# A change to a kernel

A Trainium2 kernel in raw Bass for eight cores. Each change is traced through the code before it is run; then its result is given, and at the end why.

## The inputs

From the reference program:

~~~python
kernel_name = 'mk_xattn_ffn_d4_seqx_r8_328d9b'
~~~

The reference program's inputs, by name, type and shape, before any split over the cores:

~~~text
x: float32 [32, 64, 128]
ctx_1024: float32 [32, 64, 128]
mask_BxS2_if0: int32 [32, 64]
L0_xattn_Wq: float32 [128, 128]
L0_xattn_bq: float32 [128]
L0_xattn_Wk: float32 [128, 128]
L0_xattn_bk: float32 [128]
L0_xattn_Wv: float32 [128, 128]
L0_xattn_bv: float32 [128]
L0_xattn_Wo: float32 [128, 128]
L0_xattn_bo: float32 [128]
L0_ffn_U1: float32 [128, 32]
L0_ffn_V1: float32 [32, 512]
L0_ffn_b1: float32 [512]
L0_ffn_U2: float32 [512, 32]
L0_ffn_V2: float32 [32, 128]
L0_ffn_b2: float32 [128]
L1_xattn_W_ih: float32 [512, 256]
L1_xattn_W_hh: float32 [512, 128]
L1_xattn_b_ih: float32 [512]
L1_xattn_b_hh: float32 [512]
L1_xattn_Wq: float32 [128, 128]
L1_xattn_Wout: float32 [128, 256]
L1_xattn_b_out: float32 [128]
L1_ffn_up: float32 [8, 256, 128]
L1_ffn_gate: float32 [8, 256, 128]
L1_ffn_down: float32 [8, 128, 256]
L1_ffn_router: float32 [8, 128]
L1_ffn_w_up_s: float32 [256, 128]
L1_ffn_w_gate_s: float32 [256, 128]
L1_ffn_w_down_s: float32 [128, 256]
L2_xattn_igate_kernel: float32 [384, 4]
L2_xattn_igate_bias: float32 [4]
L2_xattn_fgate_kernel: float32 [384, 4]
L2_xattn_fgate_bias: float32 [4]
L2_xattn_outnorm_scale: float32 [128]
L2_ffn_w1: float32 [512, 128]
L2_ffn_conv_w: float32 [512, 1, 3]
L2_ffn_conv_b: float32 [512]
L2_ffn_w2: float32 [128, 512]
L3_xattn_Wk: float32 [128, 128]
L3_xattn_bk: float32 [128]
L3_xattn_Wv: float32 [128, 128]
L3_xattn_bv: float32 [128]
L3_xattn_Wq: float32 [128, 128]
L3_xattn_bq: float32 [128]
L3_xattn_Woff: float32 [80, 128]
L3_xattn_boff: float32 [80]
L3_xattn_Wo: float32 [128, 128]
L3_xattn_bo: float32 [128]
L3_ffn_Wr: float32 [128, 8]
L3_ffn_rb: float32 [8]
L3_ffn_W1: float32 [8, 128, 256]
L3_ffn_W2: float32 [8, 256, 128]
L3_ffn_W3: float32 [8, 128, 256]
L3_ffn_Ws1: float32 [128, 256]
L3_ffn_Ws2: float32 [256, 128]
L3_ffn_Ws3: float32 [128, 256]
~~~

## The kernel

This version passes the check below. Parts that the changes do not touch are left out, as marked.

~~~python
import itertools
import math
import numpy as np
import concourse.bass as bass
import concourse.mybir as mybir
from concourse.bass_utils import run_bass_kernel_spmd
from contextlib import ExitStack
F32 = mybir.dt.float32
BF16 = mybir.dt.bfloat16
I32 = mybir.dt.int32
ALU = mybir.AluOpType
ACT = mybir.ActivationFunctionType
# ... lines 13 to 64 left out
def build(nc, w, mask, out):
    ctx = ExitStack()
    with ctx:
# ... lines 68 to 71 left out
        ps = ctx.enter_context(nc.psum_tensor("ps", [128, 8, 512], F32))
        v, loaded = {}, {}
        tiles = {}
        for pack, parts in PACKS.items():
            tiles[pack] = sb("pack_" + pack, [128, sum(c for _, _, c in parts)])
# ... lines 77 to 113 left out
        LNB = 3
        ln_q, ln_r = sb("ln_q", [128, TOK]), sb("ln_r", [128, TOK])
        ln_centred, ln_squared, ln_var, ln_std, ln_done = [sem("ln_" + s) for s in ("centred", "squared", "var", "std", "done")]
        def ln_index(c, which):
            if (c, which) == (0, 4):
                return 12
            if (c, which) == (1, 0):
                return 11
            return 7 + 5 * c + which
        def ln_tensor(pe, h, n, src, cols, centre="centre", mean="mean", alone=False):
            nc.tensor.matmul(ps[:, LNB, 0:cols], v[centre], src, start=True, stop=True).then_inc(ln_centred, 1)
# ... lines 125 to 127 left out
            nc.tensor.matmul(ps[:, LNB, 256:256 + cols], v[mean], ln_q[:, 0:cols], start=True, stop=True).wait_op(ln_squared, n + 1, GE).then_inc(ln_var, 1)
# ... lines 129 to 132 left out
        ln_log, ln_logs = sem("ln_log"), itertools.count(1)
        table_of = sb("table_of", [128, 16])
        tables = itertools.count()
# ... lines 136 to 138 left out
        def ln_scalar(act, h, n, cols, eps, early=False):
# ... lines 140 to 142 left out
            nc.scalar.activation(ln_q[:, 0:cols], ps[:, LNB, 0:cols], ACT.Square).wait_op(ln_centred, n + 1, GE).then_inc(ln_squared, 1)
            yield h + 1
            r = ln_r[:, 0:cols]
            nc.scalar.activation(r, ps[:, LNB, 256:256 + cols], ACT.Ln, bias=eps[:, :]).wait_op(ln_var, n + 1, GE).then_inc(ln_log, 1)
            nc.scalar.activation(r, r, ACT.Exp, scale=-0.5).wait_op(ln_log, next(ln_logs), GE).then_inc(ln_std, 1)
        def ln_vector(dve, n, cols, dst):
            shape = list(dst.shape)
            c, r = ps[:, LNB, 0:cols], ln_r[:, 0:cols]
            if len(shape) == 3:
                c, r = [a.rearrange("p (a b) -> p a b", a=shape[1]) for a in (c, r)]
            nc.vector.tensor_tensor(dst, c, r, ALU.mult).wait_op(ln_std, n + 1, GE).then_inc(ln_done, 1)
# ... lines 154 to 157 left out
        def lnc_index(n):
            return n - 3 if n < ln_index(0, 4) else 8
        def lnc_bank(n):
            return LNB if n < ln_index(0, 4) else 0
# ... lines 162 to 182 left out
        def lnc_vector(dve, u, n, cols, dst, eps, groups=1):
# ... lines 184 to 192 left out
            nc.vector.tensor_tensor(dst, c, r, ALU.mult).wait_op(lnc_copied, lnc_index(n) + 1, GE).then_inc(ln_done, 1)
# ... lines 194 to 207 left out
        def drain(work):
            for _ in work:
# ... lines 210 to 228 left out
        a1_q8, a1_k8, a1_v8t = [early(GRP, R * 4) for _ in range(3)]
# ... lines 230 to 263 left out
        def a1_scores(pe, h):
            if h == 0:
                pe.wait_ge(a1_proj_copied, 2)
            else:
                pe.wait_ge(a1_rest_copied, A1_NEXT if h == 1 else A1_NEXT + A1_LAST)
                pe.wait_ge(ln_done, 3 if h == 1 else 5)
# ... lines 270 to 390 left out
        def f2_tensor(pe, u, part):
# ... lines 392 to 395 left out
            nc.tensor.matmul(ps[0:RANK, 7, 0:n].rearrange("p (b t) -> p b t", b=B), v["u1"], xn_bt[:, :, t0:t1], start=True,
                             stop=True).wait_op(ln_done, 2 * part + 2, GE).then_inc(f2_p_ready, 1)
# ... lines 398 to 482 left out
        def early_norm(part, which):
            at = EARLY["ln", part, which]
            return {0: at, "v": EARLY["var", part, which], 1: EARLY["done", part, which]}
        def first_tensor(pe):
# ... lines 487 to 497 left out
            for which in (1, 2):
                pe.wait_ge(x_done, done(0, which))
                yield from ln_tensor(pe, 0, which, x_bt[:, :, t0:t1], B * (t1 - t0))
                if which == 1:
# ... lines 502 to 529 left out
        def early_tensor(pe):
            u = EARLY
            for part in (1, 2):
# ... lines 533 to 546 left out
                for which in (1, 2):
                    yield u["ln", part, which]
                    pe.wait_ge(x_done, done(part, which))
                    yield from lnc_tensor(pe, early_norm(part, which), 2 * part + which, x_bt[:, :, t0:t1], B * (t1 - t0))
                    if which == 1:
# ... lines 552 to 608 left out
        l_fill16 = sb("l_fill16", [128, 384], BF16)
# ... lines 610 to 624 left out
        (l_setup, l_scaled, l_pre_ready, l_pre_copied, l_gates_ready, l_tanh_ready, l_uv_ready, l_cell_ready, l_ct_ready, l_tc_ready, l_h_ready, l_scored, l_hp_ready,
         l_max_ready, l_exp_ready, l_pt_ready, l_sum_ready, l_rcp_ready, l_ctx_ready, l_y_ready, l_attn_ready, l_ch_ready, l_zeroed) = [sem("l_" + s) for s in (
             "setup", "scaled", "pre_ready", "pre_copied", "gates_ready", "tanh_ready", "uv_ready", "cell_ready", "ct_ready", "tc_ready", "h_ready", "scored", "hp_ready",
             "max_ready", "exp_ready", "pt_ready", "sum_ready", "rcp_ready", "ctx_ready", "y_ready", "attn_ready", "ch_ready", "zeroed")]
        l_o_ready = sem("l_o_ready")
        w_x, w_a, w_h = [v[k].rearrange("p (j n) -> p j n", j=4) for k in ("w_x", "w_a", "w_h")]
        L_SETUP, L_SCALED = 8, 6
        L_TOTAL, FILL, FILL_BEFORE, FILL_AFTER = 72, 384, 4, 3
        def l_gpsimd(pool):
            for t, value in ((l_bias16, 0.0), (l_ones16, 0.0), (l_zero16, 0.0), (l_hm, 0.0), (l_tt, 0.0)):
                full = t[:, :, :] if len(t.shape) == 3 else t[:, :]
                nc.gpsimd.memset(full, value).then_inc(l_setup, 1)
            nc.gpsimd.memset(l_fill16[:, :], 0.0).then_inc(l_setup, 1)
            have(pool, "lstm")
            nc.gpsimd.tensor_copy(l_rowmask[:, :], v["rowmask"]).then_inc(l_setup, 1)
            nc.gpsimd.tensor_copy(l_colmask[:, :], v["colmask"]).then_inc(l_setup, 1)
            gate_of = lambda t, g: t[:, :, 32 * g:32 * g + 32]
            for ap, by in ((gate_of(w_x, 2), 2.0), (gate_of(w_a, 2), 2.0), (w_h[:, :, 0:64], 0.5), (gate_of(w_h, 3), 0.5), (v["wout_h"], 0.5)):
                nc.gpsimd.tensor_scalar(ap, ap, by, None, ALU.mult).then_inc(l_scaled, 1)
            pstep(pool, nc.gpsimd.tensor_tensor(l_bias[:, :], v["b_ih"], v["b_hh"], ALU.add))
            g = l_bias[:, :].rearrange("p (j n) -> p j n", j=4)[:, :, 64:96]
            pstep(pool, nc.gpsimd.tensor_scalar(g, g, 2.0, None, ALU.mult))
            pool.wait_ge(l_setup, L_SETUP)
            for k in range(3):
                row = slice(32 * k, 32 * k + 1)
                pstep(pool, nc.gpsimd.tensor_copy(l_part[:, :], l_bias[:, :]))
                pstep(pool, nc.gpsimd.tensor_copy(l_bias16[row, :], l_part[row, :]))
                ins = nc.gpsimd.memset(l_ones16[row, :], 1.0)
                pstep(pool, ins)
                if k < 2:
                    pstep(pool, nc.gpsimd.tensor_copy(l_rest[:, :], l_part[:, :]))
                    pstep(pool, nc.gpsimd.tensor_tensor(l_bias[:, :], l_bias[:, :], l_rest[:, :], ALU.subtract))
            nc.gpsimd.engine_nop().then_inc(l_scaled, 1)
        def l_pre_tensor(pe):
            have(pe, "lstm")
            nc.tensor.matmul(ps[:, SC, 0:TOK], v["l_wq"], cT, start=True, stop=True).then_inc(l_pre_ready, 1)
            for k in range(2):
                for b in range(B):
                    keys = cT[:, T * b + 32 * k:T * b + 32 * k + 32]
                    mm = nc.tensor.matmul(ps[32 * b:32 * b + 32, GATES[1], cut(k, 128)], keys, v["wout_c"], start=True, stop=True)
            mm.then_inc(l_pre_ready, 1)
        def l_clear_tensor(pe):
            pe.wait_ge(a1_rest_copied, A1_NEXT)
            pe.wait_ge(l_zeroed, 1)
            pe.wait_ge(l_setup, L_SETUP)
            for bank in GATES:
                nc.tensor.matmul(ps[:, bank, 0:288], l_zero16[:, 0:128], l_zero16[:, :], start=True, stop=True)
            nc.tensor.matmul(ps[:, SC, L_TOTAL:L_TOTAL + 1], v["mean"], l_pone[:, :], start=True, stop=True)
        l_pone = sb("l_pone", [128, 1])
        def l_pre_vector(dve):
            nc.vector.memset(l_pone[:, :], 1.0).then_inc(l_zeroed, 1)
            nc.vector.tensor_scalar(l_cq[:, :], ps[:, SC, 0:TOK], 0.5, None, ALU.mult).wait_op(l_pre_ready, 1, GE).then_inc(l_pre_copied, 1)
            nc.vector.tensor_tensor(l_cw[:, :, :], ps[:, GATES[1], 0:256].rearrange("p (a b) -> p a b", a=2), spread(v["b_out"], 1, 2), ALU.add).wait_op(l_pre_ready, 2, GE).then_inc(l_pre_copied, 1)
        score = ps[:, SC, 0:T + 1]
        hpart = [ps[:, bank, 128:256] for bank in GATES]
        ctxt = [ps[:, bank, 256:288] for bank in GATES]
        total = ps[:, SC, L_TOTAL:L_TOTAL + 1]
        def gates_of(t):
            return ps[:, GATES[t % 2], 0:128]
        def l_gates_x(t):
            g = gates_of(t)
            for j in range(4):
                nc.tensor.matmul(g[32 * j:32 * j + B], xn[:, t:TOK:T], w_x[:, j, :], start=True, stop=False)
            for j in range(4):
                mm = nc.tensor.matmul(g[32 * j:32 * j + B], l_ones16[:, :], l_bias16[:, cut(j, 128)], start=False, stop=t == 0)
            return mm
# ... lines 691 to 696 stand in the diff
                for j in range(4):
                    mm = nc.tensor.matmul(g[32 * j:32 * j + B], l_attn[:, t - 1, 0:B], w_a[:, j, :], start=False, stop=True)
                    if j == 0:
                        mm.wait_op(l_attn_ready, t, GE)
                mm.then_inc(l_gates_ready, 1)
            if t + 1 < T:
                l_gates_x(t + 1)
            l_fill(SHORT.get(3 * t, 0) if pending(3 * t) else FILL_BEFORE)
            for j in range(4):
                nc.tensor.matmul(score[32 * j:32 * j + 32], l_rowmask[:, cut(j, 32)], l_colmask[:, :], start=True, stop=False)
            meanwhile(3 * t)
            for j in range(B):
                mm = nc.tensor.matmul(score[32 * j:32 * j + B, 0:T], l_hm[:, cut(j, B)], l_cq[:, cut(j, T)], start=False, stop=True)
                if j == 0:
                    mm.wait_op(l_h_ready, t + 1, GE)
            mm.then_inc(l_scored, 1)
            for b in range(B):
                mm = nc.tensor.matmul(hpart[t % 2][32 * b:32 * b + 32], l_h[:, b:b + 1].broadcast_to([128, 32]), v["wout_h"], start=True, stop=True)
            mm.then_inc(l_hp_ready, 1)
            if t + 1 < T:
                g = gates_of(t + 1)
                for j in range(4):
                    nc.tensor.matmul(g[32 * j:32 * j + B], l_h, w_h[:, j, :], start=False, stop=False)
            meanwhile(3 * t + 1)
            for j in range(4):
                mm = nc.tensor.matmul(total[32 * j:32 * j + B], v["rowsel"], l_sum[:, :], start=True, stop=True)
                if j == 0:
                    mm.wait_op(l_exp_ready, t + 1, GE)
            mm.then_inc(l_sum_ready, 1)
            pe.wait_ge(l_ch_ready, t + 1)
            for k in range(2):
                for j in range(4):
                    mm = nc.tensor.matmul(ctxt[t % 2][32 * j:32 * j + B], l_pt[:, 32 * k:32 * k + B], l_ch[:, k, cut(j, 32)], start=k == 0, stop=k == 1)
                    if k == j == 0:
                        mm.wait_op(l_pt_ready, t + 1, GE)
            mm.then_inc(l_ctx_ready, 1)
            if pending(3 * t + 2):
                meanwhile(3 * t + 2)
                if 3 * t + 2 in SHORT:
                    pe.wait_ge(l_rcp_ready, t + 1)
                    l_fill(SHORT[3 * t + 2])
            else:
                pe.wait_ge(l_rcp_ready, t + 1)
                l_fill(FILL_AFTER)
        def l_step_vector(dve, t, meanwhile):
            nc.vector.scalar_tensor_tensor(l_uv[:, :, :], l_tt[:, 0:2, :], 1.0, l_tt[:, 2:5:2, :], ALU.add, ALU.mult).wait_op(l_tanh_ready, t + 1, GE).then_inc(l_uv_ready, 1)
            nc.vector.scalar_tensor_tensor(l_tt[:, 4, :], l_uv[:, 1, :], 0.5, l_uv[:, 0, :], ALU.mult, ALU.add).wait_op(l_uv_ready, t + 1, GE).then_inc(l_cell_ready, 1)
            nc.vector.transpose(l_ct[:, :], l_tt[:, 4, :]).wait_op(l_cell_ready, t + 1, GE).then_inc(l_ct_ready, 1)
            begin(nc.vector.transpose(l_ot[:, :], l_tt[:, 3, :]).wait_op(l_o_ready, t + 1, GE))
            dve.wait_ge(v_step, counts["v"])
            nc.vector.scalar_tensor_tensor(l_h, l_ot[:, 0:B], 1.0, l_tc[:, :], ALU.add, ALU.mult).wait_op(l_tc_ready, t + 1, GE).then_inc(l_h_ready, 1)
            meanwhile(3 * t)
            nc.vector.tensor_reduce(l_nmax[:, :], score, AX.X, ALU.max, negate=True).wait_op(l_scored, t + 1, GE).then_inc(l_max_ready, 1)
            nc.vector.tensor_tensor(l_ch[:, :, :], l_cw[:, :, :], spread(hpart[t % 2], 1, 2), ALU.add).wait_op(l_hp_ready, t + 1, GE).then_inc(l_ch_ready, 1)
            nc.vector.transpose(l_pt[:, :], l_p[:, 0:T]).wait_op(l_exp_ready, t + 1, GE).then_inc(l_pt_ready, 1)
            nc.vector.reciprocal(l_rcp[:, :], total).wait_op(l_sum_ready, t + 1, GE).then_inc(l_rcp_ready, 1)
            meanwhile(3 * t + 1)
            nc.vector.transpose(l_attn[:, t, :], l_y[:, :]).wait_op(l_y_ready, t + 1, GE).then_inc(l_attn_ready, 1)
            meanwhile(3 * t + 2)
        def l_step_scalar(act, t, meanwhile):
            nc.scalar.activation(l_tt[:, 0:3, :].rearrange("p a b -> p (a b)"), gates_of(t)[:, 0:96], ACT.Tanh, scale=0.5).wait_op(l_gates_ready, t + 1, GE).then_inc(l_tanh_ready, 1)
            nc.scalar.activation(l_tt[:, 3, :], gates_of(t)[:, 96:128], ACT.Tanh, scale=0.5).then_inc(l_o_ready, 1)
            nc.scalar.activation(l_tc[:, :], l_ct[:, 0:B], ACT.Tanh, scale=0.5).wait_op(l_ct_ready, t + 1, GE).then_inc(l_tc_ready, 1)
            meanwhile(3 * t)
            nc.scalar.activation(l_p[:, :], score, ACT.Exp, bias=l_nmax[:, :], accum_out=l_sum[:, :]).wait_op(l_max_ready, t + 1, GE).then_inc(l_exp_ready, 1)
            meanwhile(3 * t + 1)
# ... lines 763 to 780 left out
        LN_MIX8 = ln_index(2, 0)
# ... lines 782 to 799 left out
        def mx_tensor(pe, h, c):
# ... lines 801 to 804 left out
            nln = ln_index(c, 0)
            pe.wait_ge(ln_done, nln + 1)
            for i in range(tiles_):
                mm = nc.tensor.matmul(ps[0:size, LNB, cut(i, E)], mx_xn[:, cut(i, size)], v["router1"], start=True, stop=True)
# ... lines 809 to 813 left out
            def turn():
                pe.wait_ge(mx_weights, n + 1)
                for i in range(tiles_):
                    mm = nc.tensor.matmul(ps[0:E, LNB, 64 + size * i:64 + size * i + size], mx_wtok[0:size, i, 0:E], mx_ident[0:size, 0:size],
                                          start=True, stop=True)
                mm.then_inc(mx_turned, 1)
            def spread_weight(e):
# ... lines 821 to 824 left out
                nc.tensor.matmul(ps[:, LNB, 0:cols], mx_pick[1][:, e, :], mx_wrow[0:E, 0:cols],
# ... lines 826 to 864 left out
        def mx_vector(dve, h, c, route):
# ... lines 866 to 868 left out
            nln = ln_index(c, 0)
            dve.wait_ge(ln_done, nln + 1)
            def weigh(i):
# ... lines 872 to 876 left out
                else:
                    nc.vector.scalar_tensor_tensor(mx_xw[i % 2][:, 0:cols], ps[:, LNB, 0:cols], 0.5, mx_xn[:, 0:cols],
# ... lines 879 to 891 left out
            yield from route(h, dve, ps[0:size, LNB, 0:tiles_ * E].rearrange("p (j e) -> p j e", e=E), tiles_, size, n)
# ... lines 893 to 896 left out
            nc.vector.tensor_copy(mx_wrow[0:E, 0:cols], ps[0:E, LNB, 64:64 + cols]).then_inc(mx_wrow_ready, 1)
# ... lines 898 to 919 left out
        LAST_UP, LAST_SPREAD, LAST_N = (UP_BANK, 0), (LNB, 1), 2
# ... lines 921 to 924 left out
        def m8_tensor(pe):
# ... lines 926 to 928 left out
            pe.wait_ge(ln_done, LN_MIX8 + 1)
            for i in range(PAIRS):
                mm = nc.tensor.matmul(ps[:, LNB, cut(i, E)], mx_xn[:, cut(i, NB)], v["router2"], start=True, stop=True)
# ... lines 932 to 969 left out
            for i in range(PAIRS):
                mm = nc.tensor.matmul(ps[0:rows, LNB, 64 + NB * i:64 + NB * i + NB], mx_wtok[:, i, :], mx_ident[:, :], start=True, stop=True)
# ... lines 972 to 983 left out
        def m8_vector(dve):
            n, cols, rows = 9 * LAST_N, TOK, PICK_PARTS * E
            have(dve, "moe2")
            dve.wait_ge(ln_done, LN_MIX8 + 1)
# ... lines 988 to 1007 left out
            for stage in m8_route(0, dve, ps[:, LNB, 0:PAIRS * E].rearrange("p (j e) -> p j e", e=E), PAIRS, NB, LAST_N):
# ... lines 1009 to 1012 left out
            nc.vector.tensor_copy(mx_wrow[0:rows, 0:cols], ps[0:rows, LNB, 64:64 + cols]).then_inc(mx_wrow_ready, 1)
# ... lines 1014 to 1032 left out
        def ms_tensor(pe, u):
            tiles_, size, _ = mx_sizes(0)
# ... lines 1035 to 1037 left out
            pe.wait_ge(ln_done, ln_index(0, 0) + 1)
            for i in range(tiles_):
                mm = nc.tensor.matmul(ps[0:size, LNB, cut(i, E)], mx_xn[:, cut(i, size)], v["router1"], start=True, stop=True)
# ... lines 1041 to 1059 left out
            def spread_weight(e):
# ... lines 1061 to 1064 left out
                nc.tensor.matmul(ps[:, LNB, 0:cols], mx_pick[1][:, e, :], mx_wrow[0:E, 0:cols], start=True, stop=True).then_inc(mx_spread, 1)
# ... lines 1066 to 1075 left out
            for i in range(tiles_):
                mm = nc.tensor.matmul(ps[0:E, LNB, 64 + size * i:64 + size * i + size], mx_wtok[0:size, i, 0:E], mx_ident[0:size, 0:size], start=True, stop=True)
# ... lines 1078 to 1097 left out
        def ms_vector(dve, u):
            tiles_, size, _ = mx_sizes(0)
            cols = tiles_ * size
            have(dve, "moe1")
            def weigh(i):
                if i >= 2:
                    dve.wait_ge(mx_up_ready, i - 1)
                nc.vector.scalar_tensor_tensor(mx_xw[i % 2][:, 0:cols], ps[:, LNB, 0:cols], 0.5, mx_xn[:, 0:cols], ALU.mult, ALU.mult).wait_op(mx_spread, i, GE).then_inc(mx_xw_ready, 1)
# ... lines 1106 to 1116 left out
            dve.wait_ge(ln_done, ln_index(0, 0) + 1)
            begin(nc.vector.tensor_copy(logits, ps[0:size, LNB, 0:tiles_ * E].rearrange("p (j e) -> p j e", e=E)).wait_op(mx_routed, 1, GE))
# ... lines 1119 to 1126 left out
            nc.vector.tensor_copy(mx_wrow[0:E, 0:cols], ps[0:E, LNB, 64:64 + cols]).wait_op(mx_turned, 1, GE).then_inc(mx_wrow_ready, 1)
# ... lines 1128 to 1142 left out
        def ms_scalar(act, u):
            cols = B * (RANGE_A[0][1] - RANGE_A[0][0])
            yield u["first"]
            nc.scalar.activation(mx_xw[0][:, 0:cols], mx_xn[:, 0:cols], ACT.Copy, scale=0.5).wait_op(ln_done, ln_index(0, 0) + 1, GE).then_inc(mx_xw_ready, 1)
# ... lines 1147 to 1164 left out
        def m8_route(h, dve, logits, tiles_, size, n):
# ... lines 1166 to 1174 left out
            for k, which in enumerate((m_hot1, m_hot2)):
                step(nc.vector.tensor_tensor(here(m_r), here(which), here(m_logits), ALU.mult))
# ... lines 1177 to 1205 left out
        (l5_set, l5_gates, l5_gcopied, l5_abs, l5_logf_ready, l5_run, l5_gf, l5_rows, l5_nm_ready, l5_qk, l5_mb, l5_fmb, l5_log, l5_d, l5_c, l5_sums, l5_en_ready,
# ... lines 1207 to 1221 left out
            pe.wait_ge(l5_set, L5_SET)
            for i in range(PAIRS):
                mm = nc.tensor.matmul(ps[:, 5, cut(i, 2 * NH)], cT[:, cut(i, KEYS)], gw[:, 1, :], start=True, stop=True)
            mm.then_inc(l5_pre, 1)
        def l5_pre_vector(dve):
            have(dve, "mid")
            src = ps[:, 5, 0:PAIRS * 2 * NH].rearrange("p (i n) -> p i n", i=PAIRS)
            begin(nc.vector.tensor_tensor(l5_gpre[:, :, :], src, spread(v["gb"], 1, PAIRS), ALU.add).wait_op(l5_pre, 1, GE))
        SERIES = [2.0 / (2 * k + 1) for k in range(8)]
        l5_z, l5_z2 = [sb("l5_" + k, [128, PAIRS * NH]) for k in ("z", "z2")]
        l5_q = sb("l5_q", [128, 4, PAIRS * NH])
        l5_even, l5_odd = sb("l5_even", [128, 4]), sb("l5_odd", [128, 4])
        l5_z_ready = sem("l5_z_ready")
        l5_squared = sem("l5_squared")
        def l5_log_gpsimd(pool):
            for k in range(4):
                nc.gpsimd.memset(l5_even[:, k:k + 1], SERIES[2 * k]).then_inc(l5_squared, 1)
                nc.gpsimd.memset(l5_odd[:, k:k + 1], SERIES[2 * k + 1]).then_inc(l5_squared, 1)
            n = PAIRS * NH
            z, z2 = l5_z[:, :], l5_z2[:, :]
            pool.wait_ge(l5_squared, 8)
            pool.wait_ge(l5_z_ready, 1)
            pstep(pool, nc.gpsimd.tensor_tensor(z2, z, z, ALU.mult))
            q = l5_q[:, :, :]
            pstep(pool, nc.gpsimd.tensor_tensor(q, spread(l5_odd[:, :], 2, n), spread(z2, 1, 4), ALU.mult))
            nc.gpsimd.tensor_tensor(z2, z2, z2, ALU.mult).then_inc(l5_squared, 1)
            pstep(pool, nc.gpsimd.tensor_tensor(q, q, spread(l5_even[:, :], 2, n), ALU.add))
            pool.wait_ge(l5_squared, 9)
            odd, even = l5_q[:, 1:4:2, :], l5_q[:, 0:4:2, :]
            pstep(pool, nc.gpsimd.tensor_tensor(odd, odd, spread(z2, 1, 2), ALU.mult))
            nc.gpsimd.tensor_tensor(z2, z2, z2, ALU.mult).then_inc(l5_squared, 1)
            pstep(pool, nc.gpsimd.tensor_tensor(even, even, odd, ALU.add))
            pool.wait_ge(l5_squared, 10)
            low, high = l5_q[:, 0, :], l5_q[:, 2, :]
            pstep(pool, nc.gpsimd.tensor_tensor(high, high, z2, ALU.mult))
            least = l5_z2[:, :].rearrange("p (a b) -> p a b", a=PAIRS)
            nc.gpsimd.tensor_scalar(least, l5_gate[:, :, NH:2 * NH], 0.0, None, ALU.min).then_inc(l5_squared, 1)
            pstep(pool, nc.gpsimd.tensor_tensor(low, low, high, ALU.add))
            pstep(pool, nc.gpsimd.tensor_tensor(low, low, z, ALU.mult))
            pool.wait_ge(l5_squared, 11)
            nc.gpsimd.tensor_tensor(l5_logf[:, :, :], least, low.rearrange("p (a b) -> p a b", a=PAIRS), ALU.subtract).then_inc(l5_logf_ready, 1)
        SCORES = ((1, 1, 2, 2, 2, 0, 0), (2, 1, 0, 0, 0, 1, 4))
        def l5_tensor(pe, u, c):
            a0, a1 = RANGE_A[c]
            nq = 2 * (a1 - a0)
            pe.wait_ge(ln_done, ln_index(c, 1) + 1)
            for i in range(PAIRS):
                mm = nc.tensor.matmul(ps[:, 7, cut(i, 2 * NH)], l5_xn[:, cut(i, KEYS)], gw[:, 0, :], start=True, stop=True)
            mm.then_inc(l5_gates, 1)
            heads = iter([(i, h) for i in range(PAIRS) for h in range(NH)])
            def scores(stage):
                for i, h in (next(heads) for _ in range(SCORES[c][stage])):
                    q = l5_xn_bt[:, 2 * i:2 * i + 2, a0:a1]
                    mm = nc.tensor.matmul(ps[:, 4 + i, cut(h, nq)].rearrange("p (b t) -> p b t", b=2), l5_k[:, i, h, :], q, start=True, stop=True)
                    if h == NH - 1:
                        mm.then_inc(l5_qk, 1)
            scores(0)
            yield u["abs"]
            scores(1)
            yield u["series"]
            scores(2)
            yield u["more"]
            scores(3)
            yield u["still"]
            scores(4)
            yield u["run"]
# ... lines 1288 to 1293 stand in the diff
                    mm = nc.tensor.transpose(ps[0:NH, LNB, TOK * k + KEYS * i:TOK * k + KEYS * i + KEYS], src[:, i, :], ident)
            mm.then_inc(l5_rows, 1)
            scores(6)
            nm_bt = l5_nm[:, :].rearrange("p (b t) -> p b t", b=B)
            fm_bt = l5_fm[:, :].rearrange("p (b t) -> p b t", b=B)
            for i in range(PAIRS):
                for h in range(NH):
                    yield u["pick", NH * i + h]
                    if i == h == 0:
                        pe.wait_ge(l5_nm_ready, c + 1)
                    mm = nc.tensor.matmul(ps[:, 6 + i, cut(h, nq)].rearrange("p (b t) -> p b t", b=2), v["pick128"][:, cut(h, 128)], nm_bt[:, 2 * i:2 * i + 2, a0:a1],
                                          start=True, stop=True)
                mm.then_inc(l5_mb, 1)
            yield u["pick", PAIRS * NH]
# ... lines 1308 to 1319 stand in the diff
            cols = PAIRS * nq
            gate = l5_gate
            yield u["gates"]
            nc.vector.tensor_tensor(gate[:, :, :], ps[:, 7, 0:PAIRS * 2 * NH].rearrange("p (a b) -> p a b", a=PAIRS), l5_gpre[:, :, :],
                                    ALU.add).wait_op(l5_gates, c + 1, GE).then_inc(l5_gcopied, 1)
            yield u["series"]
            fa, z, z2 = l5_fa[:, :, :], *[t[:, :].rearrange("p (a b) -> p a b", a=PAIRS) for t in (l5_z, l5_z2)]
            if c == 0:
                begin(nc.vector.tensor_scalar(z2, fa, 2.0, None, ALU.add).wait_op(l5_abs, 2, GE))
                step(nc.vector.reciprocal(z2, z2))
                end(nc.vector.tensor_tensor(z, fa, z2, ALU.mult)).then_inc(l5_z_ready, 1)
            else:
                nc.vector.scalar_tensor_tensor(l5_logf[:, :, :], gate[:, :, NH:2 * NH], 0.0, fa, ALU.min, ALU.subtract).wait_op(l5_abs, 2 + 3, GE).then_inc(l5_logf_ready, 1)
            yield u["run"]
            run = ps[:, 7, 64:64 + PAIRS * NH].rearrange("p (a b) -> p a b", a=PAIRS)
            nc.vector.tensor_tensor(l5_g[:, :, :], gate[:, :, 0:NH], run, ALU.subtract).wait_op(l5_run, c + 1, GE).then_inc(l5_gf, 1)
            nc.vector.tensor_copy(l5_f[:, :, :], run).then_inc(l5_gf, 1)
            yield u["scan"]
            begin(nc.vector.tensor_tensor_scan(l5_nm[:, :], v["reset"], ps[0:NH, LNB, 0:TOK], -BIG, ALU.add, ALU.max).wait_op(l5_rows, c + 1, GE))
            yield u["fm"]
            end(nc.vector.tensor_tensor(l5_fm[:, :], ps[0:NH, LNB, TOK:2 * TOK], l5_nm[:, :], ALU.add)).then_inc(l5_nm_ready, 1)
            causal = v["causal"].rearrange("p (b t) -> p b t", b=2)[:, :, a0:a1]
            for i in range(PAIRS):
                e = l5_e[i][:, :, 0:nq]
                yield u["bias", i]
                begin(nc.vector.tensor_tensor(e, ps[:, 6 + i, 0:NH * nq].rearrange("p (h s) -> p h s", h=NH), spread(l5_g[:, i, :], 2, nq), ALU.add).wait_op(l5_mb, 2 * c + i + 1, GE))
                yield u["causal", i]
                end(nc.vector.tensor_tensor(e.rearrange("p h (b t) -> p h b t", b=2), e.rearrange("p h (b t) -> p h b t", b=2), spread(causal, 1, NH), ALU.min)).then_inc(l5_log, 1)
            for i in range(PAIRS):
                e = l5_e[i][:, :, 0:nq]
                yield u["c", i]
                dve.wait_ge(l5_d, 2 * c + i + 1)
                nc.vector.scalar_tensor_tensor(e, ps[:, 4 + i, 0:NH * nq].rearrange("p (h s) -> p h s", h=NH), DH ** -0.5, e, ALU.mult, ALU.mult).wait_op(l5_qk, 2 * c + i + 1, GE).then_inc(l5_c, 1)
            yield u["n"]
            dve.wait_ge(l5_en_ready, c + 1)
            dve.wait_ge(l5_abs_ready, c + 1)
            n = l5_n[:, 0:cols]
            begin(nc.vector.tensor_tensor(n, n, l5_en[:, 0:cols], ALU.max))
            step(nc.vector.tensor_scalar(n, n, 1e-6, None, ALU.add))
            first, second = l5_n[:, 0:cols // 2], l5_n[:, cols // 2:cols]
            yield u["inverse", 0]
            step(nc.vector.reciprocal(first, first))
            yield u["inverse", 1]
            step(nc.vector.reciprocal(second, second))
            yield u["h"]
            end(nc.vector.tensor_tensor(l5_h[:, 0:cols], ps[:, 6, 0:cols], n, ALU.mult)).then_inc(l5_h_ready, 1)
        def l5_scalar(act, u, c):
            a0, a1 = RANGE_A[c]
            nq = 2 * (a1 - a0)
            cols = PAIRS * nq
            f = l5_gate[:, :, NH:2 * NH]
            fa = l5_fa[:, :, :]
            yield u["abs"]
            nc.scalar.activation(fa, f, ACT.Abs).wait_op(l5_gcopied, c + 1, GE).then_inc(l5_abs, 1)
            nc.scalar.activation(fa, fa, ACT.Exp, scale=-1.0).wait_op(l5_abs, 2 * c + 1, GE).then_inc(l5_abs, 1)
            if c == 1:
                nc.scalar.activation(fa, fa, ACT.Ln, bias=1.0).wait_op(l5_abs, 2 + 2, GE).then_inc(l5_abs, 1)
            for i in range(PAIRS):
                e = l5_e[i][:, :, 0:nq]
                yield u["exp", i]
                nc.scalar.activation(e, e, ACT.Exp).wait_op(l5_log, 2 * c + i + 1, GE).then_inc(l5_d, 1)
                if i == 0:
                    yield u["en"]
                    nc.scalar.activation(l5_en[:, 0:cols], ps[:, LNB, 0:cols], ACT.Exp, scale=-1.0).wait_op(l5_fmb, c + 1, GE).then_inc(l5_en_ready, 1)
            yield u["absn"]
            nc.scalar.activation(l5_n[:, 0:cols], ps[:, 6, 256:256 + cols], ACT.Abs).wait_op(l5_sums, 2 * c + 2, GE).then_inc(l5_abs_ready, 1)
        hn = sb("hn", [128, PAIRS * QA])
        def l5_add_vector(dve, c):
            a0, a1 = RANGE_A[c]
            xs = x_bt[:, :, a0:a1]
            nc.vector.scalar_tensor_tensor(xs, hn[:, 0:B * (a1 - a0)].rearrange("p (b t) -> p b t", b=B), v["scale"], xs, ALU.mult, ALU.add).wait_op(ln_done, ln_index(c, 2) + 1, GE).then_inc(x_done, 1)
# ... lines 1391 to 1442 left out
        def b6_tensor(pe, u, c):
# ... lines 1444 to 1446 left out
            pe.wait_ge(ln_done, ln_index(c, 3) + 1)
# ... lines 1448 to 1554 left out
        SPREAD_BANKS, LEAD = ((D7_MISC,), (D7_MISC, LNB, 4, 5)), (1, 3)
# ... lines 1556 to 1561 left out
        def d7_pre_tensor(pe, which, half):
            bank, weight = (4, "k_w") if which == 0 else (A1_LAST_BANK, "v_w")
# ... lines 1564 to 1568 left out
        def d7_pre_vector(dve, which):
            bank, dst, bias, ready = ((4, d7_kr, "k_b", d7_kr_ready), (A1_LAST_BANK, d7_vr, "v_b", d7_vr_ready))[which]
            nc.vector.tensor_tensor(dst[:, :, :], ps[:, bank, :].rearrange("p (b d) -> p b d", b=B), spread(v[bias], 1, B), ALU.add).wait_op(d7_kv, which + 1, GE).then_inc(ready, 1)
# ... lines 1572 to 1599 left out
        def d7_tensor(pe, h, c):
# ... lines 1601 to 1604 left out
            nc.tensor.matmul(ps[:, D7_MISC, 0:NB], v["q_w"], d7_xn[:, :], start=True, stop=True).wait_op(ln_done, ln_index(c, 4) + 1, GE)
# ... lines 1606 to 1747 left out
            return r0, r1, B * (r1 - r0)
        SAMPLED, NORM8, ROUTE8 = 0, 0, 2
        def units_beside():
            u, last = {}, BESIDE - 1
            def put(stage, *groups):
                nonlocal last
                u[stage], last = placed(last, *groups)
            norm = (1, (0,)), (2, ("v",)), (2, (1,))
            put("norm4", *norm)
            items = [(third, ((name, i),)) for i in range(1, len(ITEMS)) for third, name in ((0, "gate"), (1, "product"), (2, "up"))]
            put("mix4", (0, ("first",)), (1, ("best", "hot")), (2, ("up0",)), *items, (0, ("last", "add")))
            put("norm5", *norm)
            put("lstm5", (0, ("gates",)), (1, ("abs",)), (2, ("series",)), (0, ("more",)), (2, ("still",)), (0, ("run",)), (2, ("rows", "scan")), (0, ("fm",)),
                (2, [("pick", 0), ("pick", 1), ("pick", 2)]), (0, [("pick", 3), ("pick", 4), ("pick", 5), ("bias", 0)]), (1, [("causal", 0)]),
                (2, [("pick", 6), ("pick", 7), ("bias", 1), ("exp", 0)]), (0, [("pick", 8), ("causal", 1)]), (1, [("c", 0), ("exp", 1)]), (2, ["en", ("c", 1)]),
                (0, [("sums", 0), ("sums", 1)]), (1, ("absn", "n")), (2, [("inverse", 0), ("inverse", 1)]), (0, ("h",)))
            put("heads5", *norm)
            put("norm6", (0, (0,)), (1, ("v",)), (1, (1,)))
            put("ffn6", (2, ("first",)), (0, [("x", "max")]), (1, [("x", "scale"), ("x", ("round", 0))]), (2, [("x", ("worth", 0)), ("x", ("round", 1))]), (0, [("x", ("worth", 1))]),
                (1, ("turn",)), (2, [("up", 0), ("up", 1)]), (0, [("up", 2), ("up", 3), ("copy", 0), ("copy", 1)]), (1, [("copy", 2), ("copy", 3)]),
                (2, [("mid", 0), ("mid", 1)]), (0, [("mid", 2), ("mid", 3), ("conv", 0)]), (1, [("conv", 1)]), (2, [("conv", 2), ("conv", 3)]), (0, [("conv", 4)]), (1, [("conv", 5)]),
                (2, [("conv", 6), ("conv", 7)]), (0, ("tanh",)), (1, ("silu",)), (2, [("h", 0), ("h", 1)]), (0, [("h", 2), ("h", 3)]), (1, [("hidden", "max")]),
                (2, [("hidden", "scale")]), (0, [("hidden", ("round", 0))]), (1, [("hidden", ("worth", 0))]), (2, [("hq", 0), ("hq", 1), ("hq", 2), ("hq", 3), "hqt"]),
                (0, [("out", 0), ("out", 1), ("out", 2), ("out", 3), "add"]))
            put("norm7", *norm)
            return u
        def units_alone():
            u, first = {}, 1
            def put(stage, count, *groups):
                nonlocal first
                u[stage] = {name: first + n for n, names in enumerate(groups) for name in names}
                u[stage]["at"] = first
                first += count
            put("norm4", 2)
            put("mix4", len(ITEMS) + 3)
            put("norm5", 2)
            put("lstm5", 8, ("gates",), ("abs", "series", "more", "still"), ("run",), ("rows", "scan", "fm"), [("pick", n) for n in range(4)] + [("bias", 0), ("causal", 0)],
                [("pick", n) for n in range(4, 9)] + [("bias", 1), ("causal", 1), ("exp", 0), "en", ("c", 0)], [("exp", 1), ("c", 1), ("sums", 0)], [("sums", 1), "absn", "n", ("inverse", 0), ("inverse", 1), "h"])
            put("heads5", 2)
            put("norm6", 2)
            put("ffn6", 9, ["first"] + [("x", k) for k in ("max", "scale", ("round", 0), ("worth", 0), ("round", 1), ("worth", 1))], ("turn",),
                [("up", k) for k in range(FB)] + [("copy", k) for k in range(FB)], [("mid", k) for k in range(FB)] + [("conv", k) for k in range(4)], [("conv", k) for k in range(4, 8)],
                ("tanh", "silu"), [("h", k) for k in range(FB)] + [("hidden", k) for k in ("max", "scale", ("round", 0), ("worth", 0))], [("hq", k) for k in range(FB)] + ["hqt"],
                [("out", k) for k in range(FB)] + ["add"])
            put("norm7", 2)
            return u
        BESIDE = 3 * RANGE_A[0][1]
        UNITS = units_beside(), units_alone()
        SHORT = {}
        for part in (1, 2):
            SHORT[EARLY["p", part]] = SHORT[EARLY["out", 2]] = 2
            for which in (1, 2):
                SHORT[EARLY["var", part, which]] = SHORT[EARLY["done", part, which]] = 1
        for stage in ("norm4", "norm5", "heads5", "norm7"):
            SHORT[UNITS[0][stage]["v"]] = SHORT[UNITS[0][stage][1]] = 1
        def later_tensor(pe, c):
            a0, a1, na = width(c, False)
            r0, r1, _ = width(c, True)
            u = UNITS[c]
            def norm(stage, which, src, cols, *weights):
                yield u[stage][0] if c == 0 else u[stage]["at"]
                if which == 2:
                    pe.wait_ge(l5_h_ready, c + 1)
                else:
                    pe.wait_ge(x_done, done(c, (3, 4, None, 5, 6)[which]))
                if c == 0:
# ... lines 1814 to 1819 stand in the diff
                yield from ms_tensor(pe, u["mix4"])
            else:
                yield u["mix4"]["at"]
                yield from mx_tensor(pe, u["mix4"]["at"], c)
            yield from norm("norm5", 1, x_bt[:, :, a0:a1], na)
            yield u["lstm5"]["gates"]
            yield from l5_tensor(pe, u["lstm5"], c)
# ... lines 1827 to 1832 stand in the diff
            a0, a1, na = width(c, False)
            u = UNITS[c]
            def norm(stage, which, cols, dst):
                if c == 0:
                    yield from lnc_vector(dve, u[stage], ln_index(c, which), cols, dst, HEAD_EPS if which == 2 else LN_EPS, groups=NH if which == 2 else 1)
                else:
                    yield u[stage]["at"] + 1
                    ln_vector(dve, ln_index(c, which), cols, dst)
            yield BESIDE if c == 0 else 0
            dve.wait_ge(l_attn_ready, a1)
            xs = x_bt[:, :, a0:a1]
            nc.vector.tensor_tensor(xs, xs, l_attn[:, a0:a1, 0:B].rearrange("p t b -> p b t"), ALU.add).then_inc(x_done, 1)
            yield from norm("norm4", 0, na, mx_xn[:, 0:na])
            if c == 0:
                yield u["mix4"]["first"]
                yield from ms_vector(dve, u["mix4"])
            else:
                yield from mx_vector(dve, u["mix4"]["at"], c, m4_route)
            yield from norm("norm5", 1, na, l5_xn_bt[:, :, a0:a1])
            yield from l5_vector(dve, u["lstm5"], c)
            yield from norm("heads5", 2, na, hn[:, 0:na])
            l5_add_vector(dve, c)
            yield from norm("norm6", 3, na, b6_xn[:, 0:na])
            yield from b6_vector(dve, u["ffn6"], c)
            yield from norm("norm7", 4, NB, d7_xn[:, :])
        def later_scalar(act, c):
            _, _, na = width(c, False)
            u = UNITS[c]
            def norm(stage, which, cols, eps):
                if c == 0:
                    return lnc_scalar(act, u[stage], ln_index(c, which), cols)
                return ln_scalar(act, u[stage]["at"], ln_index(c, which), cols, eps, early=which < 4)
            if c == 1:
                table(ACT.Ln)
            yield from norm("norm4", 0, na, eps_ln)
            if c == 0:
                yield from ms_scalar(act, u["mix4"])
            else:
                yield from mx_scalar(act, u["mix4"]["at"], c)
                table(ACT.Ln)
            yield from norm("norm5", 1, na, eps_ln)
            yield from l5_scalar(act, u["lstm5"], c)
            yield from norm("heads5", 2, na, eps_head)
            yield from norm("norm6", 3, na, eps_ln)
            if c == 1:
                table(ACT.Tanh)
            yield from b6_scalar(act, u["ffn6"], c)
            yield from norm("norm7", 4, NB, eps_ln)
        def later_gpsimd(pool):
            na, nb = B * (RANGE_A[0][1] - RANGE_A[0][0]), NB
            lnc_gpsimd(pool, ln_index(0, 0), na)
            d7_setup_gpsimd(pool)
            lnc_gpsimd(pool, ln_index(0, 1), na)
            l5_log_gpsimd(pool)
            lnc_gpsimd(pool, ln_index(0, 2), na, NH)
            lnc_gpsimd(pool, ln_index(0, 3), na)
            lnc_gpsimd(pool, ln_index(0, 4), nb)
        def sampled_tensor(pe, c):
            yield SAMPLED
            yield from d7_tensor(pe, SAMPLED, c)
        def last_tensor(pe):
            yield NORM8
            pe.wait_ge(x_done, done(1, 6))
            pe.wait_ge(d7_added, 2)
            yield from ln_tensor(pe, NORM8, LN_MIX8, x, TOK, alone=True)
            m8_tensor(pe)
# ... lines 1899 to 1905 left out
        def prepare_tensor(pe):
# ... lines 1907 to 1909 left out
            for at, which, half in ((93, 0, 0), (96, 0, 1), (99, 1, 0), (102, 1, 1)):
                yield at
                d7_pre_tensor(pe, which, half)
# ... lines 1913 to 1947 left out
        def side_by_side(*works):
            heads = [(slots, work, next(work, None)) for work, slots in works]
            while any(unit is not None for _, _, unit in heads):
                k = min((n for n in range(len(heads)) if heads[n][2] is not None), key=lambda n: heads[n][0](heads[n][2]))
                slots, work, _ = heads[k]
# ... lines 1953 to 1975 left out
        def _(sp):
# ... lines 1977 to 1992 left out
        def _(pool):
# ... lines 1994 to 2008 left out
        def _(pe):
# ... lines 2010 to 2013 left out
            pe.wait_ge(ln_done, 1)
# ... lines 2015 to 2018 left out
            pe.wait_ge(ln_done, 3)
            l_gates_x(0).then_inc(l_gates_ready, 1)
            rest, meanwhile, pending = in_thirds(merged(early_tensor(pe), project_tensor(pe), prepare_tensor(pe), later_tensor(pe, 0)))
            for t in range(T):
                for part in (1, 2):
                    if t + 1 == RANGE_0[part][0]:
                        pe.wait_ge(ln_done, 2 * part + 3)
# ... lines 2026 to 2030 left out
        def _(dve):
# ... lines 2032 to 2038 left out
            rest, meanwhile, _ = in_thirds(merged(early_vector(dve), project_vector(dve), prepare_vector(dve), later_vector(dve, 0)))
# ... lines 2040 to 2045 left out
        def _(act):
# ... lines 2047 to 2049 left out
            rest, meanwhile, _ = in_thirds(early_scalar(act), later_scalar(act, 0))
# ... lines 2051 to 2055 left out
def constants():
# ... lines 2057 to 2063 left out
    colmask = np.zeros((2, T + 1), np.float32)
    colmask[0, :T], colmask[1, T] = -BIG, -BIG
    rowsel = np.zeros((128, B), np.float32)
    for j in range(B):
        rowsel[32 * j + j, j] = 1
    reset = np.zeros((NH, TOK), np.float32)
# ... lines 2070 to 2083 left out
def laid_out(a):
# ... lines 2085 to 2087 left out
    for k in "qkv":
        wide = np.zeros((128, R, 32), np.float32)
        wide[:, :, :DR] = a["L0_xattn_W" + k].T.reshape(128, R, DR)
        o["w" + k] = wide.reshape(128, -1)
        tall = np.zeros((B, 32, R), np.float32)
        tall[:, :DR] = a["L0_xattn_b" + k].reshape(R, DR).T
        o["b" + k] = tall.reshape(128, R)
    wo = np.zeros((4, 32, 4, 128), np.float32)
# ... lines 2096 to 2135 left out
def pack(parts, values):
    whole = np.zeros((128, sum(c for _, _, c in parts)), np.float32)
# ... lines 2138 to 2142 left out
def build_program():
    nc = bass.Bass("TRN2", target_bir_lowering=False)
    w = {n: nc.dram_tensor("in_" + n, (128, sum(c for _, _, c in parts)), F32, kind="ExternalInput").ap() for n, parts in PACKS.items()}
# ... lines 2146 to 2154 left out
    for core in range(NCORES):
# ... lines 2156 to 2167 left out
~~~

## The check

Each version is built for the chip and then run in the instruction-level simulator with its race detector on. The run must end, and the outputs must be finite and agree with the reference within bounds. A version can fail by a data race, a semaphore race, a deadlock, NaN or inf, wrong values, a read of memory that it has not written, or a refusal by the build. The simulator fills memory that was never written with NaN and refuses most reads of bytes that still belong to an earlier tile.

## Change 1, to the kernel above

~~~diff
--- before.py
+++ after.py
@@ -691,6 +691,9 @@
         def l_fill(count):
             for _ in range(count):
                 nc.tensor.matmul(ps[:, SC, 128:128 + FILL], l_fill16[:, 0:128], l_fill16[:, 0:FILL], start=True, stop=True)
+        def zeros(count, c0, c1):
+            for _ in range(count):
+                nc.tensor.matmul(ps[:, LNB, c0:c1], l_fill16[:, 0:128], l_fill16[:, 0:c1 - c0], start=True, stop=True)
         def l_step_tensor(pe, t, meanwhile, pending):
             if t > 0:
                 g = gates_of(t)
@@ -1288,6 +1291,8 @@
             nc.tensor.matmul(ps[:, 7, 64:64 + PAIRS * NH], v["tri"], l5_logf[:, :, :].rearrange("p a b -> p (a b)"), start=True, stop=True).wait_op(l5_logf_ready, c + 1, GE).then_inc(l5_run, 1)
             scores(5)
             yield u["rows"]
+            if c == 1:
+                zeros(3, 0, 384)
             pe.wait_ge(l5_gf, 2 * c + 2)
             for k, src in enumerate((l5_g, l5_f)):
                 for i in range(PAIRS):
@@ -1308,12 +1313,16 @@
             nc.tensor.matmul(ps[:, LNB, 0:PAIRS * nq].rearrange("p (b t) -> p b t", b=B), v["pick32"], fm_bt[:, :, a0:a1], start=True, stop=True).then_inc(l5_fmb, 1)
             for i in range(PAIRS):
                 yield u["sums", i]
+                if c == 1:
+                    zeros(2, 128, 512)
                 pe.wait_ge(l5_c, 2 * c + i + 1)
                 for k in range(2):
                     for h in range(NH):
                         left = v["ctok"][:, D * i + DH * h:D * i + DH * h + DH] if k == 0 else l5_ones[:, :]
                         mm = nc.tensor.matmul(ps[DH * h:DH * h + DH, 6, 256 * k + nq * i:256 * k + nq * i + nq], left, l5_e[i][:, h, 0:nq], start=True, stop=True)
                 mm.then_inc(l5_sums, 1)
+            if c == 1:
+                zeros(5, 128, 512)
         def l5_vector(dve, u, c):
             a0, a1 = RANGE_A[c]
             nq = 2 * (a1 - a0)
@@ -1814,6 +1823,8 @@
                     yield from lnc_tensor(pe, u[stage], ln_index(c, which), src, cols, *weights, groups=NH if which == 2 else 1)
                 else:
                     yield from ln_tensor(pe, u[stage]["at"], ln_index(c, which), src, cols, *weights, alone=which == 4)
+                    if which in (2, 3):
+                        zeros(6, 384, 512)
             yield from norm("norm4", 0, x_bt[:, :, a0:a1], na)
             if c == 0:
                 yield u["mix4"]["first"]
@@ -1827,6 +1838,9 @@
             yield from norm("heads5", 2, l5_h[:, 0:na], na, "headcentre", "headmean")
             yield from norm("norm6", 3, x_bt[:, :, a0:a1], na)
             yield u["ffn6"]["first"]
+            if c == 1:
+                pe.wait_ge(ln_done, ln_index(1, 3) + 1)
+                zeros(8, 0, 384)
             yield from b6_tensor(pe, u["ffn6"], c)
             yield from norm("norm7", 4, x_bt[:, :, r0:r1], NB)
         def later_vector(dve, c):
~~~

### Trace

**Step 1. The hunks.**
- H1: new helper `zeros(count, c0, c1)`, matmuls of `l_fill16` (bf16) into `ps[:, LNB, c0:c1]`, bank 3, no semaphore.
- H2: in `l5_tensor`, c == 1, after `yield u["rows"]`: `zeros(3, 0, 384)`.
- H3: in `l5_tensor`, c == 1: `zeros(2, 128, 512)` in each "sums" trip, before the `l5_c` wait, and `zeros(5, 128, 512)` after the loop.
- H4: in `norm`, c == 1, which 2 or 3: `zeros(6, 384, 512)` after `ln_tensor`.
- H5: before `b6_tensor`, c == 1: a wait `ln_done >= ln_index(1, 3) + 1`, then `zeros(8, 0, 384)`.

**Step 2. H1, operands.** `l_fill16` is [128, 384] bf16. The widths are 384, 384, 128 and 384, so every slice fits. The stationary operand is 128 columns, the output is fp32 and at most 384 columns in one bank. `nc.gpsimd.memset(l_fill16[:, :], 0.0).then_inc(l_setup, 1)` writes the operand, and PE passes `pe.wait_ge(l_setup, L_SETUP)` in `l_clear_tensor`, with L_SETUP = 8 counting five memsets, this one and two copies. The existing `l_fill` has the same operand form. Legality and initialisation are covered. Where `l_clear_tensor` is called is not printed, but all the added c == 1 calls come after `later_tensor(pe, 0)`.

**Step 3. H1, accumulation bits.** Does start=True in bank 3 break an open group? `first_mm` clears the bits of the whole bank, as the Trainium skill's PSUM page states. The printed LNB users are the centre and mean matmuls, router, turn, spread, transposes and the pick32 matmul, and those printed complete have start=True, stop=True or are transposes. No printed group stays open across the added calls.

**Step 4. H2, rows.** Earlier in this generator stands `pe.wait_ge(ln_done, ln_index(c, 1) + 1)`; for c = 1 the index is 7 + 5 + 1 = 13, so it waits for 14. The DVE multiply that raises it reads `ps[:, LNB, 0:cols]` and follows `ln_std`, which follows the Ln read at column 256. The reads of bank 3 for norm5 have therefore finished. The next bank 3 readers are the scan and the fm add, behind `l5_rows`, which is raised by PE after the zeros; matmuls complete in program order. The transposes rewrite columns 0:256, taking TOK = B*T = 128. Another stream's use of bank 3 here would sit in the left-out part of `d7_tensor`; `SPREAD_BANKS` names LNB only in its second entry. This hunk is ordered on the printed lines.

**Step 5. H3, first sums trip.** PE order for c = 1: pick32 matmul into `ps[:, LNB, 0:PAIRS * nq]` with `.then_inc(l5_fmb, 1)`, then zeros twice into columns 128:512, then `pe.wait_ge(l5_c, 3)`. ACT runs `nc.scalar.activation(l5_en[:, 0:cols], ps[:, LNB, 0:cols], ACT.Exp, scale=-1.0).wait_op(l5_fmb, 2, GE)`. Do they share bytes? cols = 4*(a1-a0), at most TOK = 128, so columns 0:128 against 128:512 are disjoint. Do they share a bank and quadrants? Yes: bank 3, all 128 partitions. What orders them? The zeros follow the increment that releases ACT, and between them PE waits on nothing from ACT. The read can therefore run while PE writes the bank. The PSUM page says a different address in the same bank and quadrant still collides. This is a bank conflict that nothing orders.

**Step 6. H3, second trip and tail.** Before the second trip this generator has passed only `l5_c >= 3`, which depends on `l5_d >= 3`, that is ACT's exp 0. ACT's order is exp 0, en, exp 1, so exp 0 is before en and does not cover it. Nothing in this generator orders the second pair with en either. The tail `zeros(5, 128, 512)` follows `l5_c >= 4`, which needs `l5_d >= 4`, exp 1; ScalarE is strict FIFO and exp 1 completes after en. The tail is ordered. `absn` reads bank 6, not bank 3.

**Step 7. H4, norm heads5.** `ln_tensor` issues the mean matmul into `ps[:, LNB, 256:256 + cols]` with `.then_inc(ln_var, 1)`. Lines 129 to 132 are left out; they may hold something gated by `alone`, which is False for which 2 and 3. Then come six zeros at 384:512. Bytes: 256 + cols is at most 384, so nothing is overwritten. On ACT, `nc.scalar.activation(r, ps[:, LNB, 256:256 + cols], ACT.Ln, ...)` waits for `ln_var`, index 14 + 1 = 15, and starts just as PE goes on with the zeros. Six 128-column matmuls last 6 × 56 = 336 ns warm and 6 × 107 = 642 ns cold. The ACT read falls into or near that window. DVE's `ln_vector` read of columns 0:cols follows `ln_std`, also without an order against the zeros. norm6, index 15, repeats the pattern.

**Step 8. Could a later wait rescue H4?** The next wait in this generator after norm 2's zeros is `pe.wait_ge(x_done, ...)` for norm6, after them. For norm6 the new wait `ln_done >= 16` comes after its six zeros. Neither precedes them.

**Step 9. How printed code treats this.** `l_fill` writes columns 128:512 of SC while `total` sits at column 72, and each trailing fill stands behind `pe.wait_ge(l_rcp_ready, t + 1)`, which is needed only bank-wise. The mean matmul waits for `ln_squared` although its columns differ from the centre's. Bank-level care is visible there and absent in H3 and H4.

**Step 10. H5.** `ln_done >= ln_index(1, 3) + 1` = 16 follows DVE's norm6 read, which follows the Ln read, so `zeros(8, 0, 384)` overwrites finished data. The wait is met: DVE's norm6 multiply depends on `ln_std`, not on PE work after this point. No deadlock appears.

**Step 11. Weighing.** Values stay intact bytewise, the operands are legal, and no added wait is unmet. What remains is PE writing bank 3 beside ACT's `en` read (H3), and beside ACT's Ln and DVE's multiply reads (H4), with no semaphore between. H3's pair is met first, H4's in heads5 next. The forecast is a bank conflict reported as a race. The remaining doubt is whether the detector judges by bank or only by overlapping bytes.

Verdict before the run: it fails with a data race (chance of passing: 23 in 100).

### Result

The version failed with a data race.

~~~text
PsumBankConflict: PSUM bank conflict (core 0): Activation READ(ps) and the earlier PE WRITE(ps) both use PSUM bank 3, partitions 0-31, and nothing orders them: the earlier instruction is PE instruction #3879 and engine Activation is only synchronized with PE instructions through #3877.
Prior Instruction I-4548 :  PE Matmult out=[dt.float32@ps_set+1664:[[4096, 128], [1, 384]]] in=[dt.bfloat16@l_fill16_set:[[384, 128], [1, 384]], dt.bfloat16@l_fill16_set:[[384, 128], [1, 128]]] start_tensor_calc=True stop_tensor_calc=True tile_size=(128, 128) tile_position=(0, 0) 
Current Instruction I-6945 : ACT Activation wait:S[l5_fmb]>=2 out=[dt.float32@l5_en_set:[[132, 128], [1, 124]]] in=[dt.float32@ps_set+1536:[[4096, 128], [1, 124]], 0, -1, 0] func=ActivationFunctionType.Exp  update:S[l5_en_ready]++1
~~~

## Why change 1 failed

Another version passed the same check. Against the failing version:

~~~diff
--- before.py
+++ after.py
@@ -1313,8 +1313,6 @@
             nc.tensor.matmul(ps[:, LNB, 0:PAIRS * nq].rearrange("p (b t) -> p b t", b=B), v["pick32"], fm_bt[:, :, a0:a1], start=True, stop=True).then_inc(l5_fmb, 1)
             for i in range(PAIRS):
                 yield u["sums", i]
-                if c == 1:
-                    zeros(2, 128, 512)
                 pe.wait_ge(l5_c, 2 * c + i + 1)
                 for k in range(2):
                     for h in range(NH):
@@ -1322,7 +1320,8 @@
                         mm = nc.tensor.matmul(ps[DH * h:DH * h + DH, 6, 256 * k + nq * i:256 * k + nq * i + nq], left, l5_e[i][:, h, 0:nq], start=True, stop=True)
                 mm.then_inc(l5_sums, 1)
             if c == 1:
-                zeros(5, 128, 512)
+                pe.wait_ge(l5_en_ready, 2)
+                zeros(6, 128, 512)
         def l5_vector(dve, u, c):
             a0, a1 = RANGE_A[c]
             nq = 2 * (a1 - a0)
@@ -1823,8 +1822,6 @@
                     yield from lnc_tensor(pe, u[stage], ln_index(c, which), src, cols, *weights, groups=NH if which == 2 else 1)
                 else:
                     yield from ln_tensor(pe, u[stage]["at"], ln_index(c, which), src, cols, *weights, alone=which == 4)
-                    if which in (2, 3):
-                        zeros(6, 384, 512)
             yield from norm("norm4", 0, x_bt[:, :, a0:a1], na)
             if c == 0:
                 yield u["mix4"]["first"]
~~~

The cause is `zeros(2, 128, 512)` in the first "sums" trip for c == 1. The pick32 matmul increments `l5_fmb`. ACT's `l5_en` activation needs only `l5_fmb` ≥ 2 and reads `ps[:, LNB, 0:cols]`. PE meanwhile issues both zeros before `pe.wait_ge(l5_c, ...)`.

The message shows the read at offset 1536 (bank 3), 124 columns, and the write at 1664, 384 columns. The bytes are therefore disjoint, but the bank and partitions are shared. Synchronisation reaches PE #3877, likely the pick32 matmul, and #3879 is then likely the second zero.

The deciding rule is bank-wise ordering. It stands in the message and on the Trainium skill's PSUM page.

Removing the in-loop zeros removes the unordered writes of the first trip. The tail keeps its zeros behind `pe.wait_ge(l5_en_ready, 2)`, a direct order after the read. The other removed call, `zeros(6, 384, 512)`, had the same shape against the Ln read released by `ln_var`. This is a cure, not a silencing.

A chip would be harmed when the accesses overlap: the PSUM page gives status 1004 and mostly wrong data for the colliding read. That overlap in time is not run here.

The trace in hindsight. The forecast was right, and step 5 decided it. At least three statements are false.

Step 4, "taking TOK = B*T = 128": `l_pt` is read at 32*k for k < 2 and `at` reaches 102, so T is 64 and TOK is 256. The transposes span columns 0:512.

Step 5, "at most TOK = 128": that bound is 256. The actual `cols` is 124, so the bytes stay disjoint.

Step 9 counts the `ln_squared` wait as "Bank-level care", but that matmul reads `ln_q`, which the Square writes.

Step 11's doubt is settled: the detector judges by bank. Step 7's H4 fault is not run. The passing version lacks it, as it lacks step 6's second pair. Step 4 left `d7_tensor` open on left-out lines.

To carry over. When filler matmuls are added to a PSUM bank that other engines read, check that PE has waited for every outstanding read of that bank, even where the columns are disjoint. An increment that releases the reader just before the filler orders nothing.
